# A change to a kernel

A Trainium2 kernel in Tile for eight cores. Each change is traced through the code before it is run; then its result is given, and at the end why.

## The inputs

From the reference program:

~~~python
kernel_name = 'mk_seq_postln_d2_jaxref_r8_36e66a'
~~~

The reference program's inputs, by name, type and shape, before any split over the cores:

~~~text
L0_attn_x: bfloat16 [4, 512, 512]
L0_attn_Wqkv: bfloat16 [512, 384]
L0_attn_bqkv: bfloat16 [384]
L0_attn_Wo: bfloat16 [128, 512]
L0_attn_bo: bfloat16 [512]
L0_ffn_gate_w: bfloat16 [2048, 512]
L0_ffn_gate_scale: bfloat16 [2048, 1]
L0_ffn_up_w: bfloat16 [2048, 512]
L0_ffn_up_scale: bfloat16 [2048, 1]
L0_ffn_down_w: bfloat16 [512, 2048]
L0_ffn_down_scale: bfloat16 [512, 1]
L1_attn_Wqkv: bfloat16 [512, 384]
L1_attn_bqkv: bfloat16 [384]
L1_attn_Wo: bfloat16 [128, 512]
L1_attn_bo: bfloat16 [512]
L1_ffn_w1: bfloat16 [1376, 512]
L1_ffn_w2: bfloat16 [1376, 512]
L1_ffn_w3: bfloat16 [512, 1376]
~~~

## The kernel

This version passes the check below.

~~~python
import math
import concourse.bass as bass
from concourse import mybir
from concourse.libnrt import PhysicalAddress, get_dma_mask_from_physical, logical_to_physical_core_id
from concourse.masks import make_identity
A = mybir.AluOpType
AF = mybir.ActivationFunctionType
AX = mybir.AxisListType
BF = mybir.dt.bfloat16
F32 = mybir.dt.float32
I16 = mybir.dt.int16
I32 = mybir.dt.int32
EIGHT = ("core_a", "core_b", "hbm")
NF4 = [-1.0, -0.6961928009986877, -0.5250730514526367, -0.39491748809814453, -0.28444138169288635,
       -0.18477343022823334, -0.09105003625154495, 0.0, 0.07958029955625534, 0.16093020141124725,
       0.24611230194568634, 0.33791524171829224, 0.44070982933044434, 0.5626170039176941,
       0.7229568362236023, 1.0]
BOUNDS = [(a + b) * 0.5 for a, b in zip(NF4[:-1], NF4[1:])]
NSCALE = 32766.0
def _bf(v):
    import numpy as np
    u = np.array([v], np.float32).view(np.uint32).astype(np.uint64)
    u = ((u + 0x7FFF + ((u >> 16) & 1)) >> 16) << 16
    return float(u.astype(np.uint32).view(np.float32)[0])
def _chain(codes):
    steps, acc = [], 0.0
    for c in codes:
        d = _bf(_bf(c) - acc)
        steps.append(d)
        acc = _bf(acc + d)
    return steps
def input_shard_spec():
    return {
        "L0_attn_x": (("core_a", "core_b"), None, None),
        "L0_ffn_gate_w": (EIGHT, None),
        "L0_ffn_gate_scale": (EIGHT, None),
        "L0_ffn_up_w": (EIGHT, None),
        "L0_ffn_up_scale": (EIGHT, None),
        "L0_ffn_down_w": (None, EIGHT),
        "L1_ffn_w1": (None, EIGHT),
        "L1_ffn_w2": (None, EIGHT),
        "L1_ffn_w3": (EIGHT, None),
    }
def kernel(tc, ins, outs):
    nc = tc.nc
    E = mybir.EngineType
    with tc.sbuf_pool(name="cst", bufs=1) as cp, tc.sbuf_pool(name="wk", bufs=2) as wk, tc.sbuf_pool(name="hp", bufs=1) as hp, \
            tc.psum_pool(name="ps", bufs=2) as ps, \
            tc.manual_schedule(engines={E.PE, E.Activation, E.DVE, E.Pool, E.SP}):
        _body(tc, nc, ins, outs, cp, wk, hp, ps)
def _body(tc, nc, ins, outs, cp, wk, hp, ps):
    V, S, P, T = nc.vector, nc.scalar, nc.gpsimd, nc.tensor
    out = outs[0][:, :, :].rearrange("b s d -> (b s) d")
    G = [list(range(8))]
    SC = 1.0 / math.sqrt(128.0)
    def ct(shape, dt, name):
        return cp.tile(shape, dt, name=name)
    def bank(tag, dt=F32):
        return ps.tile([128, 512] if dt == F32 else [128, 1024], dt, name=tag, tag=tag)
    xa = ct([128, 4, 512], BF, "xa")
    x_d = ins["L0_attn_x"][0, :, :].rearrange("(h p j) c -> p h (j c)", h=2, p=128, j=2)
    xv = xa[:].rearrange("p (h j) c -> p h (j c)", h=2)
    gud = ct([128, 3, 1024], BF, "gud")
    gw = gud[:, 0, :].rearrange("p (a b) -> p a b", a=2)
    uw = gud[:, 1, :].rearrange("p (a b) -> p a b", a=2)
    dw = gud[:, 2, :].rearrange("p (a b) -> p a b", a=4)
    wqkv = [ct([128, 4, 384], BF, f"wqkv{l}") for l in range(2)]
    wo = [ct([128, 512], BF, f"wo{l}") for l in range(2)]
    bqkv = [ct([128, 3], BF, f"bqkv{l}") for l in range(2)]
    bob = [ct([128, 512], BF, f"bob{l}") for l in range(2)]
    gsc = ct([128, 3, 4], BF, "gsc")
    nf = ct([128, 33, 64], BF, "nf")
    part = ct([128, 4], F32, "part")
    pall = [ct([128, 8, 2], F32, f"pall{h}") for h in range(2)]
    wz = ct([128, 128], BF, "wz")
    V.memset(wz[:], 0.0)
    def warm(n, tag="o"):
        pt = bank(tag)
        for _ in range(n):
            T.matmul(pt[:], lhsT=wz[:], rhs=wz[:].unsqueeze(1).to_broadcast([128, 4, 128]), start=True, stop=True)
    zero = ct([128, 1], F32, "zero")
    junk = ct([128, 1], BF, "junk")
    guT = [ct([128, 2, 4, 128], BF, f"guT{j}") for j in range(2)]
    guA = [ct([128, 8, 2, 4, 128], BF, f"guA{j}") for j in range(2)]
    dT = ct([128, 2, 512], BF, "dT")
    dA = ct([128, 8, 2, 512], BF, "dA")
    w12A = ct([128, 8, 1376], BF, "w12A")
    w3A = ct([128, 8, 11, 64], BF, "w3A")
    kv = ct([128, 512], BF, "kv")
    kvr = ct([128, 512], BF, "kvr")
    yo = [ct([128, 512], BF, f"yo{i}") for i in range(2)]
    g0 = guA[0][:].rearrange("p r m c h -> p (r m c h)")
    yA = [g0[:, 4096 * i:4096 * (i + 1)].rearrange("p (r d) -> p r d", r=8) for i in range(2)]
    shared = [*pall, guA[0], guA[1], dA, w12A, w3A, kvr]
    with tc.collective(replica_groups=G, shared_outs=[t[:] for t in shared], sems=13) as cc:
        P.memset(nf[:, 10:11, :], 0.0)
        P.memset(nf[:, 21:22, :], 0.0)
        P.memset(nf[:, 32:33, :], 0.0)
        P.memset(gsc[:, 0:2, 2:4], 0.0)
        w3T = ct([128, 11, 64], BF, "w3T")
        P.memset(w3T[96:128, 10, :], 0.0)
        mhalf = ct([128, 1], F32, "mhalf")
        P.memset(mhalf[:], -0.5)
        ident = ct([128, 128], BF, "ident")
        make_identity(nc, ident[:])
        ones = ct([128, 128], F32, "ones")
        P.memset(ones[:], 1.0)
        V.memset(zero[:], 0.0)
        V.memset(part[:, 3:4], 0.0)
        bqf = [ct([128, 3], F32, f"bqf{l}") for l in range(2)]
        sp = ct([128, 3, 4], F32, "sp")
        sn = ct([128, 3, 4], F32, "sn")
        def load_wqkv(l):
            nc.sync.dma_start(out=wqkv[l][:], in_=ins[f"L{l}_attn_Wqkv"][:, :].rearrange("(k p) f -> p k f", p=128))
        def load_wo(l):
            nc.sync.dma_start(out=wo[l][:], in_=ins[f"L{l}_attn_Wo"][:, :])
            nc.sync.dma_start(out=bob[l][:], in_=ins[f"L{l}_attn_bo"][:].unsqueeze(0).to_broadcast([128, 512]))
        def load_b(l, eng):
            with nc.allow_non_contiguous_dma(reason="small bias"):
                eng.dma_start(out=bqkv[l][:], in_=ins[f"L{l}_attn_bqkv"][:].rearrange("(k p) -> p k", p=128))
        nc.sync.dma_start(out=gw[:], in_=ins["L0_ffn_gate_w"][:, :].rearrange("(j p) d -> p j d", p=128))
        nc.sync.dma_start(out=uw[:], in_=ins["L0_ffn_up_w"][:, :].rearrange("(j p) d -> p j d", p=128))
        sp_pid = nc.sync.partition_id()
        half = sp_pid % 2
        nc.sync.dma_start(out=xv[:, 0:1, :], in_=x_d[:, bass.ds(half, 1), :])
        nc.sync.dma_start(out=xv[:, 1:2, :], in_=x_d[:, bass.ds(1 - half, 1), :])
        load_wqkv(0)
        nc.sync.dma_start(out=dw[:], in_=ins["L0_ffn_down_w"][:, :].rearrange("(b p) h -> p b h", p=128))
        with nc.allow_non_contiguous_dma(reason="small scales"):
            S.dma_start(out=gsc[:, 0, 0:2], in_=ins["L0_ffn_gate_scale"][:, :].rearrange("(j p) o -> p (j o)", p=128))
            S.dma_start(out=gsc[:, 1, 0:2], in_=ins["L0_ffn_up_scale"][:, :].rearrange("(j p) o -> p (j o)", p=128))
            S.dma_start(out=gsc[:, 2, 0:4], in_=ins["L0_ffn_down_scale"][:, :].rearrange("(j p) o -> p (j o)", p=128))
        load_b(0, S)
        load_wo(0)
        for w, key in ((0, "L1_ffn_w1"), (1, "L1_ffn_w2")):
            src = ins[key][:, :]
            nc.sync.dma_start(out=nf[:, 11 * w:11 * w + 10, :], in_=src[0:1280, :].rearrange("(p t) d -> p t d", t=10))
            nc.sync.dma_start(out=nf[0:96, 11 * w + 10, :], in_=src[1280:1376, :])
        w3f = ins["L1_ffn_w3"][:, :].rearrange("(pr two) h -> pr (two h)", two=2)
        for g in range(4):
            n = min(704, 2752 - 704 * g)
            nc.sync.dma_start(out=nf[32 * g:32 * g + 32, 22:33, :].rearrange("p a b -> p (a b)")[:, 0:n],
                              in_=w3f[:, 704 * g:704 * g + n])
        load_b(1, nc.sync)
        load_wqkv(1)
        load_wo(1)
        def evac_bias(dst, src, bias, eng):
            if eng == "s":
                S.activation(out=dst, in_=src, func=AF.Identity, bias=bias)
            else:
                V.tensor_scalar(out=dst, in0=src, scalar1=bias, scalar2=None, op0=A.add)
        def copy(dst, src, eng):
            if eng == "s":
                S.activation(out=dst, in_=src, func=AF.Copy)
            else:
                V.tensor_copy(dst, src)
        sems = list(cc.sems)
        def bcast(dst, src, rep, sizes=None):
            s = sems.pop(0)
            inc = cc.remote_dma_broadcast_einops(dst, src, remote_sem=s, repeat=rep, sizes=sizes)
            cc.wait_inc(s, inc, acquire=[dst])
        def peer(arm, rank):
            phys = logical_to_physical_core_id(arm.logical - arm.logical % 8 + rank, arm.node_id_4)
            return PhysicalAddress.from_phys(phys, node_id=arm.node_id_4), get_dma_mask_from_physical(arm.pa.phys, phys)
        def pair_swap(dst, src):
            s = sems.pop(0)
            for arm in tc.SwitchCoreId([mybir.EngineType.Pool]):
                pa, mask = peer(arm, arm.logical % 8 ^ 1)
                cc.remote_dma(dst, src, remote_sem=s, pid=pa.pnc, routing_id=pa.rid, dma_engine_mask=mask)
                cc.wait_inc(s, mask.bit_count(), acquire=[dst])
        def gather(dst, src):
            halves = [(range(1, 4), sems.pop(0)), (range(4, 8), sems.pop(0))]
            for arm in tc.SwitchCoreId([mybir.EngineType.Pool]):
                me = arm.logical % 8
                for ranks, s in halves:
                    if me in ranks:
                        pa, mask = peer(arm, 0)
                        cc.remote_dma(dst[:, me, :], src, remote_sem=s, pid=pa.pnc, routing_id=pa.rid, dma_engine_mask=mask)
                    if not me:
                        n = sum(peer(arm, r)[1].bit_count() for r in ranks)
                        cc.wait_inc(s, n, acquire=[dst[:, ranks[0]:ranks[-1] + 1, :]])
        am = ct([128, 33], F32, "am")
        rv = ct([128, 33], F32, "rv")
        actq, finals = [], []
        def fillA(n):
            for _ in range(n):
                if actq:
                    actq.pop(0)()
        def absmax(c):
            s = slice(11 * c, 11 * c + 11)
            V.tensor_reduce(out=am[:, s], in_=nf[:, s, :], axis=AX.X, op=A.max, apply_absolute_value=True)
            V.tensor_scalar(out=rv[:, s], in0=am[:, s], scalar1=1e-30, scalar2=1.0 / NSCALE, op0=A.max, op1=A.mult)
            V.reciprocal(rv[:, s], rv[:, s])
        nis, done = {}, [0, 0, 0]
        def scale_in(c):
            nis[c] = wk.tile([128, 704], I16, name="ni")
            def one(t):
                S.activation(out=nis[c][:, t * 64:(t + 1) * 64], in_=nf[:, 11 * c + t, :], func=AF.Copy, scale=rv[:, 11 * c + t:11 * c + t + 1])
                done[c] += 1
            actq.extend([lambda t=t: one(t) for t in range(11)])
        def nf4():
            while done[0] < 11:
                fillA(1)
            absmax(1)
            scale_in(1)
            yield 1000
            ni = nis[0]
            neg = list(zip(range(6, -1, -1), _chain(NF4[6::-1])))
            pos = list(zip(range(7, 15), _chain(NF4[8:])))
            nacc = pacc = None
            for k in range(8):
                if k < 7:
                    i, d = neg[k]
                    t = wk.tile([128, 704], BF, name="nt", bufs=5)
                    V.tensor_scalar(out=t[:], in0=ni[:], scalar1=BOUNDS[i] * NSCALE, scalar2=d, op0=A.is_le, op1=A.mult)
                    if nacc is None:
                        nacc = t
                    else:
                        a2 = wk.tile([128, 704], BF, name="na")
                        (V if k < 2 else P).tensor_tensor(out=a2[:], in0=nacc[:], in1=t[:], op=A.add)
                        nacc = a2
                    yield 690 if 0 < k < 2 else 255
                i, d = pos[k]
                t = wk.tile([128, 704], BF, name="pa") if pacc is None else wk.tile([128, 704], BF, name="pt", bufs=1)
                V.tensor_scalar(out=t[:], in0=ni[:], scalar1=BOUNDS[i] * NSCALE, scalar2=d, op0=A.is_gt, op1=A.mult)
                if pacc is None:
                    pacc = t
                else:
                    a2 = wk.tile([128, 704], BF, name="pa")
                    V.tensor_tensor(out=a2[:], in0=pacc[:], in1=t[:], op=A.add)
                    pacc = a2
                yield 690
            sm = wk.tile([128, 704], BF, name="nsum", bufs=1)
            P.tensor_tensor(out=sm[:], in0=pacc[:], in1=nacc[:], op=A.add)
            def one(t):
                S.activation(out=wq[0][:, t, :], in_=sm[:, t * 64:(t + 1) * 64], func=AF.Copy, scale=am[:, t:t + 1])
            finals.append(lambda: actq.extend([lambda t=t: one(t) for t in range(11)]))
        masks = {1: [], 2: []}
        steps = [(i, d, A.is_le) for i, d in zip(range(6, -1, -1), _chain(NF4[6::-1]))]
        steps += [(i, d, A.is_gt) for i, d in zip(range(7, 15), _chain(NF4[8:]))]
        todo = {1: list(steps), 2: list(steps)}
        accs = {}
        def mask_steps(c):
            xTf, xaf, wqf = (a[:].rearrange("p a b -> p (a b)") for a in (xT, xa, wqkv[0]))
            gf = gud[:].rearrange("p a b -> p (a b)")
            slots = [gf[:, 704 * k:704 * (k + 1)] for k in range(4)]
            slots += [a[:, 704 * k:704 * (k + 1)] for a in (xTf, xaf, wqf) for k in range(2)]
            while done[c] < 11:
                fillA(1)
            while todo[c]:
                i, d, op = todo[c].pop(0)
                t = slots.pop(0) if slots else wk.tile([128, 704], BF, name="nt", bufs=5)[:]
                V.tensor_scalar(out=t, in0=nis[c][:], scalar1=BOUNDS[i] * NSCALE, scalar2=d, op0=op, op1=A.mult)
                masks[c].append(t)
                yield 255
        def accumulate(c, n):
            for _ in range(n):
                if c not in accs:
                    accs[c] = [bank("u"), bank("g"), 0]
                acc = accs[c]
                k = acc[2]
                acc[2] += 1
                t = masks[c].pop(0)
                T.matmul(acc[0][:], lhsT=ident[:], rhs=t[:, 0:512], start=k == 0, stop=k == 14)
                T.matmul(acc[1][:, 0:192], lhsT=ident[:], rhs=t[:, 512:704], start=k == 0, stop=k == 14)
        def scaled(c, h):
            a, b = ((0, 8), (8, 11))[h]
            V.tensor_tensor(out=wq[c][:, a:b, :], in0=blocks(accs[c][h][:, 0:(b - a) * 64]),
                            in1=am[:, 11 * c + a:11 * c + b].unsqueeze(2).to_broadcast([128, b - a, 64]), op=A.mult)
        wq = [ct([128, 11, 64], BF, f"wq{c}") for c in range(3)]
        w3q = wq[2]
        wT = {}
        def finish12(c, t0, n):
            if t0 == 0:
                wT[c] = wk.tile([64, 1376], BF, name="wT")
            pt = bank("tp", BF)
            cols = 0
            for t in range(t0, t0 + n):
                r = 128 if t < 10 else 96
                T.transpose(pt[0:64, cols:cols + r], wq[c][0:r, t, :], ident[0:r, 0:r])
                cols += r
            S.activation(out=wT[c][:, t0 * 128:t0 * 128 + cols], in_=pt[0:64, 0:cols], func=AF.Copy)
        def trans12(c):
            finish12(c, 0, 8)
            finish12(c, 8, 3)
        def send12(c):
            bcast(w12A[:, 4 * c:4 * c + 4, :], wT[c][:], "R (i q) f -> S (R q) i f", {"i": 4, "q": 16})
        def scatter3():
            wT[2] = w3o = wk.tile([64, 1376], BF, name="wT")
            w3qf = w3q[:].rearrange("p a b -> p (a b)")
            for g, f0, n, odd, h0 in ((0, 0, 704, 0, 0), (1, 0, 672, 0, 704), (1, 672, 32, 1, 0), (2, 0, 704, 1, 32), (3, 0, 640, 1, 736)):
                nc.sync.dma_start(out=w3o[odd:64:2, h0:h0 + n], in_=w3qf[32 * g:32 * g + 32, f0:f0 + n])
        def finish3():
            pt = bank("tp", BF)
            w3o = wT[2]
            w3p = w3o[:, 0:1280].rearrange("o (p t) -> o t p", t=10)
            for t in range(11):
                if t < 10:
                    T.transpose(pt[:, t * 64:(t + 1) * 64], w3p[:, t, :], ident[0:64, 0:64])
                else:
                    T.transpose(pt[0:96, t * 64:(t + 1) * 64], w3o[:, 1280:1376], ident[0:64, 0:64])
            S.activation(out=w3T[:, 0:10, :].rearrange("p a b -> p (a b)"), in_=pt[:, 0:640], func=AF.Copy)
            S.activation(out=w3T[0:96, 10, :], in_=pt[0:96, 640:704], func=AF.Copy)
            bcast(w3A[:].rearrange("p r t o -> p r (t o)"), w3T[:].rearrange("p t o -> p (t o)"), "R p f -> S p R f")
        def nf4_all():
            yield from nf4()
            yield from mask_steps(1)
        gen = nf4_all()
        gen2 = mask_steps(2)
        def ts3(n):
            for _ in range(n):
                next(gen2, None)
        def fill(budget):
            while budget > 0:
                c = next(gen, None)
                if c is None:
                    return
                budget -= c
        def blocks(t):
            return t.rearrange("p (a b) -> p a b", b=64)
        def flat(t):
            return t.rearrange("p a b -> p (a b)")
        scr = hp.tile([128, 1024], BF, name="da")
        S.activation(out=scr[:], in_=flat(gw[:]), func=AF.Abs, accum_out=part[:, 0:1])
        V.tensor_reduce(out=part[:, 1:2], in_=flat(uw[:]), axis=AX.X, op=A.add, apply_absolute_value=True)
        bcast(pall[0][:], part[:, 0:2], "R p k -> S p R k")
        V.tensor_copy(sp[:], gsc[:])
        V.tensor_scalar(out=sn[:], in0=gsc[:], scalar1=-1.0, scalar2=None, op0=A.mult)
        V.tensor_copy(bqf[0][:], bqkv[0][:])
        xT = ct([128, 4, 512], BF, "xT")
        warm(10)
        pts = [bank("tp", BF) for _ in range(2)]
        for h in range(2):
            for c in range(4):
                for k in range(2 * h, 2 * h + 2):
                    T.transpose(pts[c // 2][:, (c % 2) * 512 + k * 128: (c % 2) * 512 + (k + 1) * 128], xa[:, k, c * 128:(c + 1) * 128], ident[:])
            if h == 0:
                warm(3)
        for c in range(4):
            copy(xT[:, c, :], pts[c // 2][:, (c % 2) * 512:(c % 2 + 1) * 512], "vs"[c % 2])
        KT = ct([128, 512], BF, "KT0")
        QT = [ct([128, 256], BF, f"QT{l}") for l in range(2)]
        V0 = ct([128, 4, 128], BF, "V0")
        qp = bank("u")
        for c in range(4):
            T.matmul(qp[:, 0:256], lhsT=wqkv[0][:, c, 0:128], rhs=xT[:, c, 0:256], start=c == 0, stop=c == 3)
        red = ct([128, 4], F32, "red")
        thr = ct([128, 2, 3], F32, "thr")
        k7 = 0.7 / (2048.0 * 512.0)
        def thresholds(h, n):
            V.tensor_reduce(out=red[:, 2 * h:2 * h + 2], in_=pall[h][:].rearrange("p r k -> p k r"), axis=AX.X, op=A.add)
            tp = bank("o")
            T.matmul(tp[:, 0:n], lhsT=ones[:], rhs=red[:, 2 * h:2 * h + n], start=True, stop=True)
            V.tensor_scalar(out=thr[:, 0, 2 * h:2 * h + n], in0=tp[:, 0:n], scalar1=k7, scalar2=None, op0=A.mult)
            V.tensor_scalar(out=thr[:, 1, 2 * h:2 * h + n], in0=tp[:, 0:n], scalar1=-k7, scalar2=None, op0=A.mult)
        thresholds(0, 2)
        kp = bank("g")
        for c in range(4):
            T.matmul(kp[:], lhsT=wqkv[0][:, c, 128:256], rhs=xT[:, c, :], start=c == 0, stop=c == 3)
        def ternary(dst_p, dst_n, src, m, col):
            V.tensor_scalar(out=dst_p, in0=src, scalar1=thr[:, 0, m:m + 1], scalar2=sp[:, m, col:col + 1], op0=A.is_gt, op1=A.mult)
            V.tensor_scalar(out=dst_n, in0=src, scalar1=thr[:, 1, m:m + 1], scalar2=sn[:, m, col:col + 1], op0=A.is_lt, op1=A.mult)
        tern = {}
        def gu_tern(j, m):
            a = wk.tile([128, 512], BF, name="ta")
            b = wk.tile([128, 512], BF, name="tb")
            ternary(a[:], b[:], (gw, uw)[m][:, j, :], m, j)
            tern[j, m] = a, b
        def gu_trans(j, m):
            a, b = tern[j, m]
            pt = bank("tp")
            for c in range(4):
                T.matmul(pt[:, c * 128:(c + 1) * 128], lhsT=a[:, c * 128:(c + 1) * 128], rhs=ident[:], start=True, stop=False)
                T.matmul(pt[:, c * 128:(c + 1) * 128], lhsT=b[:, c * 128:(c + 1) * 128], rhs=ident[:], start=False, stop=True)
            S.activation(out=guT[j][:, m, :, :].rearrange("p a b -> p (a b)"), in_=pt[:], func=AF.Copy)
        def gu_send(j):
            bcast(guA[j][:].rearrange("p r m c h -> p r (m c h)"), guT[j][:].rearrange("p m c h -> p (m c h)"),
                  "R p f -> S p R f")
        da = hp.tile([128, 4, 256], BF, name="da")
        db = hp.tile([128, 4, 256], BF, name="db")
        def d_tern(b4):
            ternary(da[:, b4, :], db[:, b4, :], dw[:, b4, :], 2, b4)
        def d_trans():
            for j in range(2):
                pt = bank("tp")
                for b4 in range(4):
                    T.matmul(pt[:, b4 * 128:(b4 + 1) * 128], lhsT=da[:, b4, j * 128:(j + 1) * 128], rhs=ident[:], start=True, stop=False)
                    T.matmul(pt[:, b4 * 128:(b4 + 1) * 128], lhsT=db[:, b4, j * 128:(j + 1) * 128], rhs=ident[:], start=False, stop=True)
                S.activation(out=dT[:, j, :], in_=pt[:], func=AF.Copy)
            bcast(dA[:].rearrange("p r j o -> p r (j o)"), dT[:].rearrange("p j o -> p (j o)"), "R p f -> S p R f")
        def bias_row(l, tag):
            bp = bank(tag)
            T.matmul(bp[:], lhsT=bqkv[l][:, 2:3].to_broadcast([128, 128]), rhs=wo[l][:], start=True, stop=True)
            b = ct([128, 512], F32, f"bo{l}")
            V.tensor_tensor(out=b[:], in0=bp[:], in1=bob[l][:], op=A.add)
            return b
        def scores(l, i, keys):
            sc = bank("o")
            n = 512 // len(keys)
            for h, kh in enumerate(keys):
                T.matmul(sc[:, h * n:(h + 1) * n], lhsT=QT[l][:, i * 128:(i + 1) * 128], rhs=kh, start=True, stop=True)
            nm = wk.tile([128, 1], F32, name=f"nm{i}")
            mx = wk.tile([128, 1], F32, name=f"mx{i}")
            V.tensor_reduce(out=mx[:], in_=sc[:], axis=AX.X, op=A.max)
            V.tensor_scalar(out=nm[:], in0=mx[:], scalar1=-SC, scalar2=None, op0=A.mult)
            pr = hp.tile([128, 512], BF, name=f"pr{i}")
            sm = wk.tile([128, 1], F32, name=f"sm{i}")
            S.activation(out=pr[:], in_=sc[:], func=AF.Exp, bias=nm[:], scale=SC, accum_out=sm[:])
            return pr, sm
        def probsT(pr, i, eng):
            pt = bank("tp", BF)
            for k in range(4):
                T.transpose(pt[:, k * 128:(k + 1) * 128], pr[:, k * 128:(k + 1) * 128], ident[:])
            pT = hp.tile([128, 4, 128], BF, name=f"pT{i}")
            copy(pT[:].rearrange("p a b -> p (a b)"), pt[:, 0:512], eng)
            return pT
        def pv_wo(l, i, pT, vals, eng):
            op = bank("u")
            for k in range(4):
                T.matmul(op[:, 0:128], lhsT=vals(k), rhs=pT[:, k, :], start=k == 0, stop=k == 3)
            oT = wk.tile([128, 128], BF, name=f"oT{i}")
            copy(oT[:], op[:, 0:128], eng)
            wp = bank("g")
            T.matmul(wp[:], lhsT=oT[:], rhs=wo[l][:], start=True, stop=True)
            return wp
        def residual(wp, sm, xb, i):
            ri = wk.tile([128, 1], F32, name=f"ri{i}")
            V.reciprocal(ri[:], sm[:])
            y = hp.tile([128, 512], F32, name=f"y{i}")
            V.scalar_tensor_tensor(out=y[:], in0=wp[:], scalar=ri[:], in1=xb[:, i, :], op0=A.mult, op1=A.add)
            return y
        def layernorm(y, dst, i, view=lambda a: a, mid=lambda: None):
            st = wk.tile([128, 6], F32, name=f"st{i}")
            V.bn_stats(out=st[:], in_=y[:])
            mv = wk.tile([128, 2], F32, name=f"mv{i}")
            V.bn_aggr(out=mv[:], in_=st[:])
            ve = wk.tile([128, 1], F32, name=f"ve{i}")
            V.tensor_scalar(out=ve[:], in0=mv[:, 1:2], scalar1=1e-5, scalar2=None, op0=A.add)
            rs = wk.tile([128, 1], F32, name=f"rs{i}")
            P.tensor_tensor(out=rs[:], in0=ve[:], in1=mhalf[:], op=A.pow)
            mid()
            V.tensor_scalar(out=dst, in0=view(y[:]), scalar1=mv[:, 0:1], scalar2=rs[:], op0=A.subtract, op1=A.mult)
        def transposed(src, dst, i, eng):
            pt = bank("tp", BF)
            for c in range(4):
                T.transpose(pt[:, c * 128:(c + 1) * 128], src[:, c * 128:(c + 1) * 128], ident[:])
            copy(dst[:, :, i * 128:(i + 1) * 128], pt[:, 0:512].rearrange("p (a b) -> p a b", a=4), eng)
        def gate_up(tiles, gl, ul, xTt, hid, n0=0, nt=256, budget=0, na=0, after=lambda: None):
            gp, up = bank("g"), bank("u")
            rows = tiles[0][1]
            for dstp, wl in ((gp, gl), (up, ul)):
                for n, (t, _) in enumerate(tiles):
                    for c in range(4):
                        T.matmul(dstp[0:rows, n * nt:(n + 1) * nt], lhsT=wl(t, c, rows), rhs=xTt[:, c, n0:n0 + nt],
                                 start=c == 0, stop=c == 3)
            N = len(tiles) * nt
            sg = wk.tile([128, 512], BF, name="sg")
            S.activation(out=sg[0:rows, 0:N], in_=gp[0:rows, 0:N], func=AF.Silu)
            t = tiles[0][0]
            V.tensor_tensor(out=hid[0:rows, t:t + len(tiles), n0:n0 + nt], in0=up[0:rows, 0:N].rearrange("p (a b) -> p a b", b=nt),
                            in1=sg[0:rows, 0:N].rearrange("p (a b) -> p a b", b=nt), op=A.mult)
            after()
            fill(budget)
            fillA(na)
        evac_bias(QT[0][:], qp[:, 0:256], bqf[0][:, 0:1], "s")
        evac_bias(KT[:], kp[:], bqf[0][:, 1:2], "s")
        for m in range(2):
            gu_tern(0, m)
        bo0 = bias_row(0, "u")
        xb = hp.tile([128, 2, 512], F32, name="xb", tag="xb")
        for m in range(2):
            gu_trans(0, m)
        gu_send(0)
        scr2 = hp.tile([128, 1024], BF, name="db")
        S.activation(out=scr2[:], in_=flat(dw[:]), func=AF.Abs, accum_out=part[:, 2:3])
        pr0, sm0 = scores(0, 0, [KT[:]])
        pr1, sm1 = scores(0, 1, [KT[:]])
        for i in range(2):
            P.tensor_tensor(out=xb[:, i, :], in0=xa[:, i, :], in1=bo0[:], op=A.add)
        vp = bank("g")
        for k in range(4):
            for c in range(4):
                T.matmul(vp[:, k * 128:(k + 1) * 128], lhsT=xT[:, c, k * 128:(k + 1) * 128],
                         rhs=wqkv[0][:, c, 256:384], start=c == 0, stop=c == 3)
        V.tensor_copy(V0[:].rearrange("p a b -> p (a b)"), vp[:])
        pT0 = probsT(pr0, 0, "v")
        pT1 = probsT(pr1, 1, "s")
        warm(2, "g")
        wp0 = pv_wo(0, 0, pT0, lambda k: V0[:, k, :], "v")
        wp1 = pv_wo(0, 1, pT1, lambda k: V0[:, k, :], "s")
        S.activation(out=junk[:], in_=zero[:], func=AF.Silu)
        bcast(pall[1][:], part[:, 2:4], "R p k -> S p R k")
        x1 = ct([128, 2, 512], BF, "x1")
        x1T = hp.tile([128, 4, 256], BF, name="x1T", tag="xTt")
        y0 = residual(wp0, sm0, xb, 0)
        layernorm(y0, x1[:, 0, :], 0, mid=lambda: gu_tern(1, 0))
        warm(5)
        transposed(x1[:, 0, :], x1T, 0, "s")
        gu_trans(1, 0)
        thresholds(1, 1)
        y1 = residual(wp1, sm1, xb, 1)
        layernorm(y1, x1[:, 1, :], 1, mid=lambda: gu_tern(1, 1))
        absmax(0)
        scale_in(0)
        hid = hp.tile([128, 16, 256], BF, name="hid", tag="hid")
        budgets = [0, 0, 1300, 1500, 1500, 1500, 1500, 1500]
        def gu0(j, i, after=(lambda: None,) * 2):
            for t, f in zip((8 * j, 8 * j + 4), after):
                gate_up([(t + k, 128) for k in range(4)], lambda t, c, r: guA[t // 8][:, t % 8, 0, c, :],
                        lambda t, c, r: guA[t // 8][:, t % 8, 1, c, :], x1T, hid, n0=i * 128, nt=128, after=f,
                        budget=budgets.pop(0), na=5)
        def gu1_trans():
            gu_trans(1, 1)
            gu_send(1)
            transposed(x1[:, 1, :], x1T, 1, "s")
            for b4 in range(3):
                d_tern(b4)
        def d_rest():
            d_tern(3)
        gu0(0, 0, (gu1_trans, d_rest))
        gu0(0, 1)
        d_trans()
        gu0(1, 0)
        bo1 = bias_row(1, "o")
        gu0(1, 1)
        V.tensor_copy(bqf[1][:], bqkv[1][:])
        x2 = ct([128, 2, 512], BF, "x2")
        x2T = hp.tile([128, 4, 256], BF, name="x2T", tag="xTt")
        kvb = {}
        def down0(i):
            dp = bank("o")
            for t in range(16):
                T.matmul(dp[:], lhsT=hid[:, t, i * 128:(i + 1) * 128], rhs=dA[:, t % 8, t // 8, :], start=t == 0, stop=t == 15)
            return dp
        def ln2(dp, i):
            y = hp.tile([128, 512], F32, name=f"y{i}")
            V.tensor_tensor(out=y[:], in0=dp[:], in1=x1[:, i, :], op=A.add)
            layernorm(y, x2[:, i, :], i, mid=lambda: fill(500) if not i else ts3(3))
        def kv_proj(i, eng):
            s = slice(i * 128, (i + 1) * 128)
            kp = bank("g")
            for c in range(4):
                T.matmul(kp[:, 0:128], lhsT=wqkv[1][:, c, 128:256], rhs=x2T[:, c, s], start=c == 0, stop=c == 3)
            evac_bias(kv[:, s], kp[:, 0:128], bqf[1][:, 1:2], "s")
            vp = bank("u")
            for c in range(4):
                T.matmul(vp[:, 0:128], lhsT=x2T[:, c, s], rhs=wqkv[1][:, c, 256:384], start=c == 0, stop=c == 3)
            copy(kv[:, 256 + i * 128:384 + i * 128], vp[:, 0:128], eng)
        def q_proj(i):
            s = slice(i * 128, (i + 1) * 128)
            qp = bank("g")
            for c in range(4):
                T.matmul(qp[:, 0:128], lhsT=wqkv[1][:, c, 0:128], rhs=x2T[:, c, s], start=c == 0, stop=c == 3)
            evac_bias(QT[1][:, s], qp[:, 0:128], bqf[1][:, 0:1], "s")
        S.activation(out=junk[:], in_=zero[:], func=AF.Exp)
        dp0 = down0(0)
        fill(9000)
        while finals:
            finals.pop()()
        fillA(len(actq))
        absmax(2)
        ln2(dp0, 0)
        scale_in(2)
        dp1 = down0(1)
        trans12(0)
        transposed(x2[:, 0, :], x2T, 0, "s")
        kv_proj(0, "s")
        q_proj(0)
        fillA(len(actq))
        accumulate(1, 6)
        xb1 = hp.tile([128, 2, 512], F32, name="xb1", tag="xb")
        P.tensor_tensor(out=xb1[:, 0, :], in0=x2[:, 0, :], in1=bo1[:], op=A.add)
        ln2(dp1, 1)
        transposed(x2[:, 1, :], x2T, 1, "v")
        accumulate(1, 1)
        kv_proj(1, "v")
        pair_swap(kvr[:], kv[:])
        q_proj(1)
        accumulate(1, 8)
        send12(0)
        P.tensor_tensor(out=xb1[:, 1, :], in0=x2[:, 1, :], in1=bo1[:], op=A.add)
        ts3(5)
        keys = [kv[:, 0:256], kvr[:, 0:256]]
        vals = lambda k: (kv, kvr)[k // 2][:, 256 + (k % 2) * 128:384 + (k % 2) * 128]
        pr0, sm0 = scores(1, 0, keys)
        pr1, sm1 = scores(1, 1, keys)
        scaled(1, 0)
        pT0 = probsT(pr0, 0, "v")
        scaled(1, 1)
        pT1 = probsT(pr1, 1, "s")
        wp0 = pv_wo(1, 0, pT0, vals, "v")
        ts3(4)
        trans12(1)
        send12(1)
        wp1 = pv_wo(1, 1, pT1, vals, "s")
        S.activation(out=junk[:], in_=zero[:], func=AF.Silu)
        accumulate(2, 7)
        x3 = ct([128, 2, 4, 8, 16], BF, "x3")
        x3T = hp.tile([128, 4, 256], BF, name="x3T", tag="xTt")
        p3 = lambda a: a.rearrange("p (R j q) -> p R j q", R=8, j=4)
        hid1 = hp.tile([128, 11, 256], BF, name="hid1", tag="hid")
        y0 = residual(wp0, sm0, xb1, 0)
        layernorm(y0, x3[:, 0].rearrange("p j R q -> p R j q"), 0, p3, mid=lambda: ts3(3))
        accumulate(2, 5)
        transposed(x3[:, 0].rearrange("p j R q -> p (j R q)"), x3T, 0, "s")
        y1 = residual(wp1, sm1, xb1, 1)
        layernorm(y1, x3[:, 1].rearrange("p j R q -> p R j q"), 1, p3, mid=lambda: ts3(3))
        accumulate(2, 3)
        scaled(2, 0)
        scaled(2, 1)
        scatter3()
        def gu1(i, between=lambda: None):
            for tl in ([(t, 128) for t in range(0, 4)], [(t, 128) for t in range(4, 8)], [(8, 128), (9, 128)], [(10, 96)]):
                gate_up(tl, lambda t, c, r: w12A[:, c, t * 128:t * 128 + r], lambda t, c, r: w12A[:, 4 + c, t * 128:t * 128 + r],
                        x3T, hid1, n0=i * 128, nt=128, budget=0)
                between()
        outv = out.rearrange("(r p j) d -> p r j d", r=8, p=128, j=2)
        def down1(i):
            dp = bank("o")
            for t in range(11):
                r = 128 if t < 10 else 96
                T.matmul(dp[:], lhsT=hid1[0:r, t, i * 128:(i + 1) * 128], rhs=w3A[0:r, :, t, :], start=t == 0, stop=t == 10)
            y = hp.tile([128, 512], F32, name=f"y{i}")
            V.tensor_tensor(out=p3(y[:]), in0=p3(dp[:]), in1=x3[:, i].rearrange("p j R q -> p R j q"), op=A.add)
            layernorm(y, yo[i][:], i)
            gather(yA[i], yo[i][:])
            with tc.If(sp_pid == 0):
                nc.sync.dma_start(out=outv[:, 0, i, :], in_=yo[i][:])
                nc.sync.dma_start(out=outv[:, 1:4, i, :], in_=yA[i][:, 1:4, :])
                nc.sync.dma_start(out=outv[:, 4:8, i, :], in_=yA[i][:, 4:8, :])
        gu1(0)
        transposed(x3[:, 1].rearrange("p j R q -> p (j R q)"), x3T, 1, "s")
        finish3()
        gu1(1)
        down1(0)
        down1(1)
~~~

## The check

Each version is built for the chip and then run in the instruction-level simulator with its race detector on. The run must end, and the outputs must be finite and agree with the reference within bounds. A version can fail by a data race, a semaphore race, a deadlock, NaN or inf, wrong values, a read of memory that it has not written, or a refusal by the build. The simulator fills memory that was never written with NaN and refuses most reads of bytes that still belong to an earlier tile. Tile gives a tile its slot at its first write; tiles of one tag take their slots in the order in which the code first writes them, while other ready work may be reordered; a deadlock over slots is found when the kernel is built. The race detector takes semaphore waits and drains, with what follows from them, as order. Queue order serves between TensorE's matmuls and transposes, except in the row-tile case below; on another engine it does not order a compute instruction's write after an earlier compute instruction's read, whatever the distance. It also counts as data races, when nothing orders them, two engines on one PSUM bank and 32-partition quadrant, reads included; two matmuls from different row tiles of one tiling mode into one bank and quadrant; and two Pool instructions in which different Q7 cores both read or both write the same 16 partitions, the cores being counted from each operand's start partition. A wait on an engine's compute instruction covers its earlier compute instructions. Most reads of SBUF or PSUM bytes last written under another tensor's name are refused, padding included.

## Change 1, to the kernel above

~~~diff
--- before.py
+++ after.py
@@ -199,16 +199,15 @@
                 done[c] += 1
             actq.extend([lambda t=t: one(t) for t in range(11)])
         def nf4():
-            while done[0] < 11:
-                fillA(1)
-            absmax(1)
-            scale_in(1)
-            yield 1000
             ni = nis[0]
             neg = list(zip(range(6, -1, -1), _chain(NF4[6::-1])))
             pos = list(zip(range(7, 15), _chain(NF4[8:])))
             nacc = pacc = None
             for k in range(8):
+                if k == 1:
+                    absmax(1)
+                    scale_in(1)
+                    yield 1000
                 if k < 7:
                     i, d = neg[k]
                     t = wk.tile([128, 704], BF, name="nt", bufs=5)
@@ -238,21 +237,38 @@
         masks = {1: [], 2: []}
         steps = [(i, d, A.is_le) for i, d in zip(range(6, -1, -1), _chain(NF4[6::-1]))]
         steps += [(i, d, A.is_gt) for i, d in zip(range(7, 15), _chain(NF4[8:]))]
-        todo = {1: list(steps), 2: list(steps)}
+        total = {1: 8, 2: 15}
         accs = {}
-        def mask_steps(c):
+        slots = []
+        def dead():
             xTf, xaf, wqf = (a[:].rearrange("p a b -> p (a b)") for a in (xT, xa, wqkv[0]))
             gf = gud[:].rearrange("p a b -> p (a b)")
-            slots = [gf[:, 704 * k:704 * (k + 1)] for k in range(4)]
-            slots += [a[:, 704 * k:704 * (k + 1)] for a in (xTf, xaf, wqf) for k in range(2)]
+            slots.extend(gf[:, 704 * k:704 * (k + 1)] for k in range(4))
+            slots.extend(a[:, 704 * k:704 * (k + 1)] for a in (xTf, xaf, wqf) for k in range(2))
+        def mask_steps(c, pairs):
             while done[c] < 11:
                 fillA(1)
-            while todo[c]:
-                i, d, op = todo[c].pop(0)
+            first = None
+            for n, (i, d, op) in enumerate(steps):
+                if c == 1 and n == 3:
+                    absmax(2)
+                    scale_in(2)
+                    yield 1000
+                while not slots and len(masks[c]) >= 7:
+                    yield 1 << 30
                 t = slots.pop(0) if slots else wk.tile([128, 704], BF, name="nt", bufs=5)[:]
                 V.tensor_scalar(out=t, in0=nis[c][:], scalar1=BOUNDS[i] * NSCALE, scalar2=d, op0=op, op1=A.mult)
-                masks[c].append(t)
                 yield 255
+                if n >= 2 * pairs:
+                    masks[c].append(t)
+                elif first is None:
+                    first = t
+                else:
+                    V.tensor_tensor(out=first, in0=first, in1=t, op=A.add)
+                    masks[c].append(first)
+                    slots.append(t)
+                    first = None
+                    yield 435
         def accumulate(c, n):
             for _ in range(n):
                 if c not in accs:
@@ -260,9 +276,13 @@
                 acc = accs[c]
                 k = acc[2]
                 acc[2] += 1
+                while not masks[c]:
+                    fill(1)
                 t = masks[c].pop(0)
-                T.matmul(acc[0][:], lhsT=ident[:], rhs=t[:, 0:512], start=k == 0, stop=k == 14)
-                T.matmul(acc[1][:, 0:192], lhsT=ident[:], rhs=t[:, 512:704], start=k == 0, stop=k == 14)
+                T.matmul(acc[0][:], lhsT=ident[:], rhs=t[:, 0:512], start=k == 0, stop=k == total[c] - 1)
+                T.matmul(acc[1][:, 0:192], lhsT=ident[:], rhs=t[:, 512:704], start=k == 0, stop=k == total[c] - 1)
+                if c == 1:
+                    slots.append(t)
         def scaled(c, h):
             a, b = ((0, 8), (8, 11))[h]
             V.tensor_tensor(out=wq[c][:, a:b, :], in0=blocks(accs[c][h][:, 0:(b - a) * 64]),
@@ -270,19 +290,19 @@
         wq = [ct([128, 11, 64], BF, f"wq{c}") for c in range(3)]
         w3q = wq[2]
         wT = {}
-        def finish12(c, t0, n):
+        def finish12(c, t0, n, tag):
             if t0 == 0:
                 wT[c] = wk.tile([64, 1376], BF, name="wT")
-            pt = bank("tp", BF)
+            pt = bank(tag, BF)
             cols = 0
             for t in range(t0, t0 + n):
                 r = 128 if t < 10 else 96
                 T.transpose(pt[0:64, cols:cols + r], wq[c][0:r, t, :], ident[0:r, 0:r])
                 cols += r
             S.activation(out=wT[c][:, t0 * 128:t0 * 128 + cols], in_=pt[0:64, 0:cols], func=AF.Copy)
-        def trans12(c):
-            finish12(c, 0, 8)
-            finish12(c, 8, 3)
+        def trans12(c, tag="tp"):
+            finish12(c, 0, 8, tag)
+            finish12(c, 8, 3, tag)
         def send12(c):
             bcast(w12A[:, 4 * c:4 * c + 4, :], wT[c][:], "R (i q) f -> S (R q) i f", {"i": 4, "q": 16})
         def scatter3():
@@ -304,12 +324,10 @@
             bcast(w3A[:].rearrange("p r t o -> p r (t o)"), w3T[:].rearrange("p t o -> p (t o)"), "R p f -> S p R f")
         def nf4_all():
             yield from nf4()
-            yield from mask_steps(1)
+            dead()
+            yield from mask_steps(1, 7)
+            yield from mask_steps(2, 0)
         gen = nf4_all()
-        gen2 = mask_steps(2)
-        def ts3(n):
-            for _ in range(n):
-                next(gen2, None)
         def fill(budget):
             while budget > 0:
                 c = next(gen, None)
@@ -347,13 +365,15 @@
         red = ct([128, 4], F32, "red")
         thr = ct([128, 2, 3], F32, "thr")
         k7 = 0.7 / (2048.0 * 512.0)
-        def thresholds(h, n):
+        def threshold_sum(h, n):
             V.tensor_reduce(out=red[:, 2 * h:2 * h + 2], in_=pall[h][:].rearrange("p r k -> p k r"), axis=AX.X, op=A.add)
             tp = bank("o")
             T.matmul(tp[:, 0:n], lhsT=ones[:], rhs=red[:, 2 * h:2 * h + n], start=True, stop=True)
+            return tp
+        def threshold_scale(tp, h, n):
             V.tensor_scalar(out=thr[:, 0, 2 * h:2 * h + n], in0=tp[:, 0:n], scalar1=k7, scalar2=None, op0=A.mult)
             V.tensor_scalar(out=thr[:, 1, 2 * h:2 * h + n], in0=tp[:, 0:n], scalar1=-k7, scalar2=None, op0=A.mult)
-        thresholds(0, 2)
+        threshold_scale(threshold_sum(0, 2), 0, 2)
         kp = bank("g")
         for c in range(4):
             T.matmul(kp[:], lhsT=wqkv[0][:, c, 128:256], rhs=xT[:, c, :], start=c == 0, stop=c == 3)
@@ -414,15 +434,19 @@
             pT = hp.tile([128, 4, 128], BF, name=f"pT{i}")
             copy(pT[:].rearrange("p a b -> p (a b)"), pt[:, 0:512], eng)
             return pT
-        def pv_wo(l, i, pT, vals, eng):
+        def pv(i, pT, vals, eng):
             op = bank("u")
             for k in range(4):
                 T.matmul(op[:, 0:128], lhsT=vals(k), rhs=pT[:, k, :], start=k == 0, stop=k == 3)
             oT = wk.tile([128, 128], BF, name=f"oT{i}")
             copy(oT[:], op[:, 0:128], eng)
+            return oT
+        def proj_o(l, oT):
             wp = bank("g")
             T.matmul(wp[:], lhsT=oT[:], rhs=wo[l][:], start=True, stop=True)
             return wp
+        def pv_wo(l, i, pT, vals, eng):
+            return proj_o(l, pv(i, pT, vals, eng))
         def residual(wp, sm, xb, i):
             ri = wk.tile([128, 1], F32, name=f"ri{i}")
             V.reciprocal(ri[:], sm[:])
@@ -445,23 +469,25 @@
             for c in range(4):
                 T.transpose(pt[:, c * 128:(c + 1) * 128], src[:, c * 128:(c + 1) * 128], ident[:])
             copy(dst[:, :, i * 128:(i + 1) * 128], pt[:, 0:512].rearrange("p (a b) -> p a b", a=4), eng)
-        def gate_up(tiles, gl, ul, xTt, hid, n0=0, nt=256, budget=0, na=0, after=lambda: None):
-            gp, up = bank("g"), bank("u")
-            rows = tiles[0][1]
-            for dstp, wl in ((gp, gl), (up, ul)):
-                for n, (t, _) in enumerate(tiles):
-                    for c in range(4):
-                        T.matmul(dstp[0:rows, n * nt:(n + 1) * nt], lhsT=wl(t, c, rows), rhs=xTt[:, c, n0:n0 + nt],
-                                 start=c == 0, stop=c == 3)
-            N = len(tiles) * nt
+        def gate(tiles, gl, xTt, n0=0, nt=256):
+            gp = bank("g")
+            mm_tiles(gp, tiles, gl, xTt, n0, nt)
+            rows, N = tiles[0][1], len(tiles) * nt
             sg = wk.tile([128, 512], BF, name="sg")
             S.activation(out=sg[0:rows, 0:N], in_=gp[0:rows, 0:N], func=AF.Silu)
-            t = tiles[0][0]
-            V.tensor_tensor(out=hid[0:rows, t:t + len(tiles), n0:n0 + nt], in0=up[0:rows, 0:N].rearrange("p (a b) -> p a b", b=nt),
+            return sg
+        def mm_tiles(dst, tiles, wl, xTt, n0, nt):
+            rows = tiles[0][1]
+            for n, (t, _) in enumerate(tiles):
+                for c in range(4):
+                    T.matmul(dst[0:rows, n * nt:(n + 1) * nt], lhsT=wl(t, c, rows), rhs=xTt[:, c, n0:n0 + nt],
+                             start=c == 0, stop=c == 3)
+        def up(sg, tiles, ul, xTt, hid, n0=0, nt=256):
+            pt = bank("u")
+            mm_tiles(pt, tiles, ul, xTt, n0, nt)
+            (t, rows), N = tiles[0], len(tiles) * nt
+            V.tensor_tensor(out=hid[0:rows, t:t + len(tiles), n0:n0 + nt], in0=pt[0:rows, 0:N].rearrange("p (a b) -> p a b", b=nt),
                             in1=sg[0:rows, 0:N].rearrange("p (a b) -> p a b", b=nt), op=A.mult)
-            after()
-            fill(budget)
-            fillA(na)
         evac_bias(QT[0][:], qp[:, 0:256], bqf[0][:, 0:1], "s")
         evac_bias(KT[:], kp[:], bqf[0][:, 1:2], "s")
         for m in range(2):
@@ -484,31 +510,40 @@
                          rhs=wqkv[0][:, c, 256:384], start=c == 0, stop=c == 3)
         V.tensor_copy(V0[:].rearrange("p a b -> p (a b)"), vp[:])
         pT0 = probsT(pr0, 0, "v")
+        absmax(0)
+        scale_in(0)
         pT1 = probsT(pr1, 1, "s")
         warm(2, "g")
         wp0 = pv_wo(0, 0, pT0, lambda k: V0[:, k, :], "v")
+        fillA(4)
         wp1 = pv_wo(0, 1, pT1, lambda k: V0[:, k, :], "s")
         S.activation(out=junk[:], in_=zero[:], func=AF.Silu)
+        fillA(7)
         bcast(pall[1][:], part[:, 2:4], "R p k -> S p R k")
         x1 = ct([128, 2, 512], BF, "x1")
         x1T = hp.tile([128, 4, 256], BF, name="x1T", tag="xTt")
         y0 = residual(wp0, sm0, xb, 0)
         layernorm(y0, x1[:, 0, :], 0, mid=lambda: gu_tern(1, 0))
-        warm(5)
+        warm(6)
         transposed(x1[:, 0, :], x1T, 0, "s")
         gu_trans(1, 0)
-        thresholds(1, 1)
         y1 = residual(wp1, sm1, xb, 1)
-        layernorm(y1, x1[:, 1, :], 1, mid=lambda: gu_tern(1, 1))
-        absmax(0)
-        scale_in(0)
+        tp = threshold_sum(1, 1)
+        def mid1():
+            threshold_scale(tp, 1, 1)
+            gu_tern(1, 1)
+        layernorm(y1, x1[:, 1, :], 1, mid=mid1)
+        fill(600)
         hid = hp.tile([128, 16, 256], BF, name="hid", tag="hid")
-        budgets = [0, 0, 1300, 1500, 1500, 1500, 1500, 1500]
+        budgets = [0, 900, 1500, 1500, 1500, 1500, 1500, 1500]
         def gu0(j, i, after=(lambda: None,) * 2):
             for t, f in zip((8 * j, 8 * j + 4), after):
-                gate_up([(t + k, 128) for k in range(4)], lambda t, c, r: guA[t // 8][:, t % 8, 0, c, :],
-                        lambda t, c, r: guA[t // 8][:, t % 8, 1, c, :], x1T, hid, n0=i * 128, nt=128, after=f,
-                        budget=budgets.pop(0), na=5)
+                tl = [(t + k, 128) for k in range(4)]
+                sg = gate(tl, lambda t, c, r: guA[t // 8][:, t % 8, 0, c, :], x1T, i * 128, 128)
+                up(sg, tl, lambda t, c, r: guA[t // 8][:, t % 8, 1, c, :], x1T, hid, i * 128, 128)
+                f()
+                fill(budgets.pop(0))
+                fillA(5)
         def gu1_trans():
             gu_trans(1, 1)
             gu_send(1)
@@ -535,7 +570,7 @@
         def ln2(dp, i):
             y = hp.tile([128, 512], F32, name=f"y{i}")
             V.tensor_tensor(out=y[:], in0=dp[:], in1=x1[:, i, :], op=A.add)
-            layernorm(y, x2[:, i, :], i, mid=lambda: fill(500) if not i else ts3(3))
+            layernorm(y, x2[:, i, :], i, mid=lambda: fill(750))
         def kv_proj(i, eng):
             s = slice(i * 128, (i + 1) * 128)
             kp = bank("g")
@@ -554,66 +589,72 @@
             evac_bias(QT[1][:, s], qp[:, 0:128], bqf[1][:, 0:1], "s")
         S.activation(out=junk[:], in_=zero[:], func=AF.Exp)
         dp0 = down0(0)
-        fill(9000)
+        fill(3500)
         while finals:
             finals.pop()()
         fillA(len(actq))
-        absmax(2)
         ln2(dp0, 0)
-        scale_in(2)
         dp1 = down0(1)
         trans12(0)
         transposed(x2[:, 0, :], x2T, 0, "s")
         kv_proj(0, "s")
         q_proj(0)
         fillA(len(actq))
-        accumulate(1, 6)
         xb1 = hp.tile([128, 2, 512], F32, name="xb1", tag="xb")
         P.tensor_tensor(out=xb1[:, 0, :], in0=x2[:, 0, :], in1=bo1[:], op=A.add)
+        fill(1500)
+        accumulate(1, 5)
         ln2(dp1, 1)
         transposed(x2[:, 1, :], x2T, 1, "v")
         accumulate(1, 1)
         kv_proj(1, "v")
         pair_swap(kvr[:], kv[:])
         q_proj(1)
-        accumulate(1, 8)
+        accumulate(1, 2)
         send12(0)
         P.tensor_tensor(out=xb1[:, 1, :], in0=x2[:, 1, :], in1=bo1[:], op=A.add)
-        ts3(5)
+        scaled(1, 0)
+        scaled(1, 1)
         keys = [kv[:, 0:256], kvr[:, 0:256]]
         vals = lambda k: (kv, kvr)[k // 2][:, 256 + (k % 2) * 128:384 + (k % 2) * 128]
         pr0, sm0 = scores(1, 0, keys)
         pr1, sm1 = scores(1, 1, keys)
-        scaled(1, 0)
+        fill(500)
+        accumulate(2, 4)
         pT0 = probsT(pr0, 0, "v")
-        scaled(1, 1)
         pT1 = probsT(pr1, 1, "s")
-        wp0 = pv_wo(1, 0, pT0, vals, "v")
-        ts3(4)
-        trans12(1)
+        fill(255)
+        op0 = pv(0, pT0, vals, "v")
+        trans12(1, "o")
         send12(1)
-        wp1 = pv_wo(1, 1, pT1, vals, "s")
+        wp0 = proj_o(1, op0)
+        op1 = pv(1, pT1, vals, "v")
+        wp1 = proj_o(1, op1)
         S.activation(out=junk[:], in_=zero[:], func=AF.Silu)
-        accumulate(2, 7)
+        accumulate(2, 4)
         x3 = ct([128, 2, 4, 8, 16], BF, "x3")
         x3T = hp.tile([128, 4, 256], BF, name="x3T", tag="xTt")
         p3 = lambda a: a.rearrange("p (R j q) -> p R j q", R=8, j=4)
         hid1 = hp.tile([128, 11, 256], BF, name="hid1", tag="hid")
         y0 = residual(wp0, sm0, xb1, 0)
-        layernorm(y0, x3[:, 0].rearrange("p j R q -> p R j q"), 0, p3, mid=lambda: ts3(3))
-        accumulate(2, 5)
+        layernorm(y0, x3[:, 0].rearrange("p j R q -> p R j q"), 0, p3, mid=lambda: fill(750))
+        accumulate(2, 4)
         transposed(x3[:, 0].rearrange("p j R q -> p (j R q)"), x3T, 0, "s")
         y1 = residual(wp1, sm1, xb1, 1)
-        layernorm(y1, x3[:, 1].rearrange("p j R q -> p R j q"), 1, p3, mid=lambda: ts3(3))
+        layernorm(y1, x3[:, 1].rearrange("p j R q -> p R j q"), 1, p3, mid=lambda: fill(9000))
         accumulate(2, 3)
         scaled(2, 0)
         scaled(2, 1)
         scatter3()
-        def gu1(i, between=lambda: None):
-            for tl in ([(t, 128) for t in range(0, 4)], [(t, 128) for t in range(4, 8)], [(8, 128), (9, 128)], [(10, 96)]):
-                gate_up(tl, lambda t, c, r: w12A[:, c, t * 128:t * 128 + r], lambda t, c, r: w12A[:, 4 + c, t * 128:t * 128 + r],
-                        x3T, hid1, n0=i * 128, nt=128, budget=0)
-                between()
+        def gu1(i):
+            g1 = lambda tl: (gate(tl, lambda t, c, r: w12A[:, c, t * 128:t * 128 + r], x3T, i * 128, 128), tl)
+            u1 = lambda sg, tl: up(sg, tl, lambda t, c, r: w12A[:, 4 + c, t * 128:t * 128 + r], x3T, hid1, i * 128, 128)
+            a = g1([(t, 128) for t in range(0, 4)])
+            b = g1([(t, 128) for t in range(4, 8)])
+            u1(*a)
+            u1(*b)
+            u1(*g1([(8, 128), (9, 128)]))
+            u1(*g1([(10, 96)]))
         outv = out.rearrange("(r p j) d -> p r j d", r=8, p=128, j=2)
         def down1(i):
             dp = bank("o")
~~~

### Trace

1. Hunks in order.
- `nf4`: `absmax(1)`/`scale_in(1)` move from the start to `k == 1`; touches tags "ni", "nt", "na", "pa".
- `mask_steps(c, pairs)`, `dead()`, shared `slots`: matrix 1 sums mask pairs in place; `absmax(2)`/`scale_in(2)` move to n == 3.
- `accumulate`: `total = {1: 8, 2: 15}`, refill loop, freed slots returned.
- `trans12`: takes a PSUM tag; the second call uses "o".
- One generator replaces `gen2`/`ts3`.
- `thresholds` split around a held "o" bank.
- `pv_wo` split into `pv` and `proj_o`; `gate_up` split into `gate` and `up`.
- Fill budgets, `accumulate` counts, positions of `scaled` and of `absmax(0)`; `gu1` runs two gates ahead.

2. Does `nf4` read `nis[0]` only after all 11 writes, now that the guard loop is gone? `scale_in(0)` queues 11; `fillA(4)` and `fillA(7)` issue all 11. `fill(600)` comes afterwards and takes two yields (255, 690). Closed.

3. Yields of `nf4`: 255, 690, 1000, 690, 690, then five times (255, 690), then 690.
- Budget 0: nothing. Budget 900: the 1000 step; matrix 1 is queued and 5 are issued.
- gu0(0,1): 690, 690, 255, then 690, 255, 690. Two `fillA(5)` bring `done[1]` to 11.
- gu0(1,0): k=4 and k=5, then k=6 and k=7.
- The first fill of gu0(1,1) issues `nsum`, runs `dead()` and starts `mask_steps(1, 7)`.

Could a mask land on live `dw` bytes? The gud slots span columns 0 to 2815, and `dw` is 2048 to 3071. `d_tern(0..3)` were issued in gu0(0,0) by `gu1_trans` and `d_rest`. The gate/up reads ended in `mid1`. `xa`, `xT` and `wqkv[0]` were last read for `xb` and `V0`. Widths of 1408 fit 2048, 2048 and 1536. Tile orders the overwrites. Closed.

4. Third "ni" tile with bufs=2: `nis[2]` needs the slot of `nis[0]`, whose last reader is the k=7 compare. It is first written after n=3 of matrix 1, later than that. No slot cycle.

5. Slot lists for matrix 1, with ten slots s0..s9. Pairs keep s0, s2, s4, s6, s8 and return s1, s3, s5, s7, s9. Then n=10 takes s1, n=11 takes s3 (returned); n=12 takes s5, n=13 takes s7 (returned); n=14 takes s9. Left are s3 and s7, neither owned by a mask. Seven sums plus one single make 8, equal to `total[1]`.

The in-place `V.tensor_tensor(out=first, in0=first, in1=t, op=A.add)` has equal start partitions and identical output and input addresses; the Trainium skill gives `tensor_tensor` no two-port mode, so the split-half overlap hazard does not arise. Rewriting `t` after that read is a dependency that Tile tracks and synchronises.

6. Trips of the mask generator. gu0(1,1), first fill: n=0, n=1, add, n=2, then the 1000 step; second: n=3, add, n=4, n=5, add. `fill(3500)` issues n=6..13 with adds, ending at −280. The `fillA` calls issue 5, 5 and the rest, so `done[2]` is 11. `ln2(dp0, 0)` with 750: n=14, then matrix 2 n=0 (s3) and n=1 (s7).

`fill(1500)`: slots are empty, so n=2..6 take five "nt" tiles; `masks[2]` then holds 7 and the generator yields `1 << 30`. Five is exactly `bufs=5`. Their predecessors were released by VectorE or Pool adds already issued.

7. `accumulate(1, 5)` returns 5 slots. `ln2(dp1, 1)` takes n=7, 8, 9, leaving 2. Then (1,1) and (1,2) make slots 5 and k=7, which meets `stop=k == total[c] - 1`. `fill(500)`: n=10, 11; `fill(255)`: n=12; the y0 `fill(750)`: n=13, 14, then exhaustion. Eight slots are returned and eight used.

Does `accumulate(2, …)` ever find `masks[2]` empty and spin in Python? Appended before the first call are n=0..10, 11 in all; 4 are popped. Before the second, 8 remain and 4 are popped. After n=12, 13, 14 there are 7, then 4 and 3 are popped. Total 15, stop at k=14. The loop `while not masks[c]` never runs.

8. Does VectorE's n=7 write wait on TensorE work that waits on VectorE? TensorE issues `accumulate(1, 5)` before `transposed(x2[:, 1, :], …)`, and its masks are earlier on VectorE. No cycle.

9. PSUM "u"/"g", bufs=2. `accs[1]` holds one of each until `scaled(1, 0)` and `scaled(1, 1)`, now before `scores`. `kv_proj(1)` and `q_proj(1)` use the other, evacuated by ScalarE or VectorE. `accs[2]` takes one of each at `accumulate(2, 4)`; the `op` banks of the two `pv` calls share the other "u", freed by `copy(oT…, "v")`.

"g" is tight: `accs[2][1]` and `wp0` hold both slots when `wp1` is first written. Is this a deadlock? `wp1` needs `residual(wp0, …)` on VectorE. Before it VectorE has the n=12 mask, the `oT0` copy and the `oT1` copy, all fed by TensorE work before `wp1`. `residual` itself reads `wp0`, `sm0` and `xb1[:, 0, :]`, issued earlier. The release follows without `wp1`; only TensorE waits, and ready VectorE work may run ahead. Closed.

10. `trans12(1, "o")`: two bf16 tiles of [128, 1024], 2 KiB each, equal to the fp32 bank. The score banks were released by the two Exp activations, and `dp0`/`dp1` by `ln2`. Transposes write `pt[0:64, 0:cols]`, and ScalarE reads exactly that. The width of 1024 bf16 is one bank. `wq[1]` is written by `scaled(1, …)` before it. "wT" still has `wT[2]` waiting only for the send of `wT[0]`.

11. `threshold_sum(1, 1)` holds an "o" bank until `mid1` reads it; nothing else takes "o" in between. `thr[:, …, 2:3]` is written before `d_tern`. The column `part[:, 3:4]` is still zeroed. `mid1` runs at once, so the closure sees the right `tp`.

12. `gate`/`up`: the positional arguments match. In `gu1`, two gates take both "g" slots and both "sg" slots; `u1(*a)` and `u1(*b)` come before the third gate, so "sg" slots free up. "g" is free because `scaled(2, 1)` and both residuals precede. The last group writes and reads rows 0:96 only.

13. Semaphores: 9 broadcasts or swaps plus 4 for the gathers make 13, in the same order on every core. Pool waits keep their sequence; the k≥2 Pool adds still depend only on earlier VectorE output. VectorE never needs a Pool add before `d_trans`, since "nt" tiles k=0, 1 are read by VectorE. No cross-core cycle.

14. Precision: pair sums of `up`-side W2 levels are rounded once to bf16, about 0.0005 on a level, below the bf16 rounding matrix 0 already takes. The pair (n=6, n=7) is disjoint, so at most one term is nonzero. Too small for wrong values.

15. No fault follows from the steps. The riskiest access is `wp1` taking a "g" slot while `accs[2]` and `wp0` hold both; `y0 = residual(wp0, sm0, xb1, 0)` closes it, as nothing ahead of it on VectorE needs `wp1`. The next riskiest, the recycled mask slots, closes by the count in steps 5 to 7. The forecast is that the version passes.

Verdict before the run: it passes the check (chance of passing: 85 in 100).

### Result

The version passed the check.

## Why change 1 passed

A near version deadlocked:

~~~text
concourse.bass_interp.DeadlockException: Deadlock detected!
Tile nt_1030 (needed by I-1031, InstTensorScalarPtr from kernel.py::258) is waiting for a slot of tag 'nt' (without tag= or offset=, a tile's tag is its name) of pool 'wk' (bufs=5); all of that tag's slots are held by nt_1020, nt_1022, nt_1024, nt_1026, nt_1028.
If the tiles on a line above must be live at the same time, raise bufs= for their tag or give some of them another tag.
Core 0, ins I-1045, InstTensorTensor from kernel.py::568 deadlocked waiting for instruction I-1031, InstTensorScalarPtr from kernel.py::258 to start in instruction I-1045
[cut]
~~~

From that version to this one:

~~~diff
--- before.py
+++ after.py
@@ -255,4 +255,6 @@
                     scale_in(2)
                     yield 1000
+                while not slots and len(masks[c]) >= 7:
+                    yield 1 << 30
                 t = slots.pop(0) if slots else wk.tile([128, 704], BF, name="nt", bufs=5)[:]
                 V.tensor_scalar(out=t, in0=nis[c][:], scalar1=BOUNDS[i] * NSCALE, scalar2=d, op0=op, op1=A.mult)
@@ -280,4 +282,6 @@
                 T.matmul(acc[0][:], lhsT=ident[:], rhs=t[:, 0:512], start=k == 0, stop=k == total[c] - 1)
                 T.matmul(acc[1][:, 0:192], lhsT=ident[:], rhs=t[:, 512:704], start=k == 0, stop=k == total[c] - 1)
+                if c == 1:
+                    slots.append(t)
         def scaled(c, h):
             a, b = ((0, 8), (8, 11))[h]
~~~

The easiest place to break was the "nt" tag (bufs=5) in `mask_steps(2, 0)`. Matrix 1 leaves two reusable slots, taken by n=0 and n=1 in `ln2(dp0, 0)`. `fill(1500)` then writes n=2 to n=6 into "nt" tiles: 5 × 255 = 1275, so 225 of the budget remains and a sixth mask would follow. `while not slots and len(masks[c]) >= 7:` stops there: the `yield 1 << 30` ends the fill. Next, `accumulate(1, 5)` returns five slots through `slots.append(t)`, and n=7 to n=9 use three of them in `ln2(dp1, 1)`.

Without both additions the near version reports nt_1030 waiting while five "nt" tiles are held. Those tiles are read only by the first two `accumulate(2, 4)` calls, which TensorE issues after `scores`; `scores` needs x2, hence ln2. I-1045, an InstTensorTensor, waits behind I-1031. By the line numbers of the diffs, line 568 of the near version is the add in `ln2`, and since `ln2(dp0, 0)` comes before `fill(1500)`, it is the add of `ln2(dp1, 1)`. That closes the cycle.

The rule comes from the message: a tile's first write waits for a slot of its tag, and, where the engine's order is pinned as by `tc.manual_schedule` in this kernel, the instruction behind it waits too. No run with only one of the two additions is shown.

On a chip. No chip run of this version is shown, and a pass in the simulator leaves that open.

The trace in hindsight. The forecast was right. Steps 5 to 7 decided it, and their slot and mask counts recount correctly: eight slots returned, eight used, 15 masks popped. Step 15 ranks `wp1` first, but the near version's failure lay in the mask slots that it ranks second.

Step 13, "Pool waits keep their sequence": by default `cc.wait_inc` executes nothing, so these are no Pool waits; accesses to the acquired buffers wait. Step 13, "VectorE never needs a Pool add before `d_trans`": `residual` reads `xb`, written by a Pool add. The same step's "depend only on earlier VectorE output" leaves out that from k=3 on the Pool adds also read the previous Pool sum, which is harmless. Step 4, "It is first written after n=3 of matrix 1": `scale_in(2)` runs before the n=3 compare, and the `fillA(5)` that follows that fill makes the first write before that compare too; it is still after the k=7 compare, so the conclusion holds.

Step 9's "ready VectorE work may run ahead" rests on the effect of `tc.manual_schedule`, which is not printed. The pass settles the slot doubts of steps 4, 6, 8 and 9 for the build.

To carry over. When filler work is issued by a budget ahead of its consumer, count the tiles live at each fill against `bufs`, and check that no first write beyond that count sits on the queue before work the consumer depends on.
